# A change to a kernel

A Trainium2 kernel in Tile. Each change is traced through the code before it is run; then its result is given, and at the end why.

## The inputs

From the reference program:

~~~python
kernel_name = 'mk_cond_seq_d2_seqx_r4_95e627'
~~~

The reference program's inputs, by name, type and shape:

~~~text
x: float32 [4, 512, 288]
cond_1152: float32 [4, 288]
L0_cond_w_adaln: float32 [288, 1728]
L0_cond_b_adaln: float32 [1728]
L0_cond_w_qkv: float32 [288, 864]
L0_cond_b_qkv: float32 [864]
L0_cond_w_proj: float32 [288, 288]
L0_cond_b_proj: float32 [288]
L0_cond_w_gate: float32 [288, 4]
L0_cond_w1: float32 [4, 288, 1152]
L0_cond_b1: float32 [4, 1152]
L0_cond_w2: float32 [4, 1152, 288]
L0_cond_b2: float32 [4, 288]
L1_cond_P: float32 [288, 64]
L1_cond_W: float32 [2016, 288]
L1_cond_b: float32 [2016]
~~~

## The kernel

This version passes the check below. Parts that the changes do not touch are left out, as marked.

~~~python
import math
from contextlib import ExitStack
import concourse.bass as bass
import concourse.tile as tile
from concourse import mybir
from concourse.bass import ds, ts
from concourse.masks import make_identity
from concourse._compat import with_exitstack
F32 = mybir.dt.float32
I32 = mybir.dt.int32
AF = mybir.ActivationFunctionType
ALU = mybir.AluOpType
AX = mybir.AxisListType
PSUM = bass.MemoryType.PSUM
DRAM = bass.MemoryType.DRAM
P = 128
# ... lines 17 to 19 left out
SQUARINGS_FAST = 6
SQUARINGS = 20
TAYLOR = 16
HALVES = 2
# ... lines 24 to 27 left out
THETA2 = 4.0
# ... lines 29 to 52 left out
):
    nc = tc.nc
    B, N, C = x.shape
    CC = C // 3
    NK = 3
    NT = N // P
    TT = B * NT
    NG = w_qk.shape[2] // P
    NH = NG * 4
    E, _, H = w1.shape
    NF = H // P
    D = pT.shape[0]
    NV = br.shape[0]
    SCALE = float(HD) ** -0.5
    const = ctx.enter_context(tc.tile_pool(name="const", bufs=1))
    big = ctx.enter_context(tc.tile_pool(name="big", bufs=1))
    ident = const.tile([P, P], F32, name="ident")
# ... lines 70 to 89 left out
    A = big.tile([D, B, D], F32, name="A")
# ... lines 91 to 123 left out
    with tc.tile_pool(name="ada", bufs=1) as ada, tc.tile_pool(
# ... lines 125 to 170 left out
    with tc.tile_pool(name="skew", bufs=1, side="right") as skew, tc.tile_pool(
        name="ps_sk", bufs=1, space=PSUM
    ) as ps_sk:
# ... lines 174 to 183 left out
            pa = ps_sk.tile([B, QV], F32, tag="pa", name=f"pa{i}")
# ... lines 185 to 191 left out
        at = 0
# ... lines 193 to 196 left out
        um = skew.tile([D, B, D], F32, name="um")
        for b in range(B):
            nc.sync.dma_start(out=um[:, b, :], in_=up[b : b + 1])
        pt = ps_sk.tile([D, B, D], F32, name="pt")
# ... lines 201 to 204 left out
    with ExitStack() as s1:
# ... lines 206 to 208 left out
        small = s1.enter_context(tc.tile_pool(name="small", bufs=4))
        ps_s = s1.enter_context(tc.tile_pool(name="ps_s", bufs=1, space=PSUM))
        ps_av = s1.enter_context(tc.tile_pool(name="ps_av", bufs=1, space=PSUM))
        ps_m = s1.enter_context(tc.tile_pool(name="ps_m", bufs=3, space=PSUM))
# ... lines 213 to 236 left out
        def layernorm_T(b, which, dst):
# ... lines 238 to 255 left out
            for k in range(NK):
                pt = ps_m.tile([P, N], F32, tag="m", name=f"pt{which}{b}{k}")
# ... lines 258 to 453 left out
        for t, pr in STEPS:
# ... lines 455 to 475 left out
    with ExitStack() as s2:
        rot = s2.enter_context(tc.tile_pool(name="rot", bufs=1))
        rs2 = s2.enter_context(tc.tile_pool(name="rs2", bufs=2))
        hp = s2.enter_context(tc.tile_pool(name="hp", bufs=2))
        accp = s2.enter_context(tc.tile_pool(name="accp", bufs=1))
        fin = s2.enter_context(tc.tile_pool(name="fin", bufs=1))
        dram = s2.enter_context(tc.tile_pool(name="dram", bufs=1, space=DRAM))
        wexp2 = s2.enter_context(tc.tile_pool(name="wexp2", bufs=2))
        ps_q = s2.enter_context(tc.tile_pool(name="ps_q", bufs=1, space=PSUM))
        ps_h = s2.enter_context(tc.tile_pool(name="ps_h", bufs=3, space=PSUM))
        ps_o = s2.enter_context(tc.tile_pool(name="ps_o", bufs=3, space=PSUM))
        ps_f = s2.enter_context(tc.tile_pool(name="ps_f", bufs=1, space=PSUM))
        weights2 = [expert_weights2(0), expert_weights2(1)]
        pt = rot.tile([D, C], F32, name="pt")
# ... lines 490 to 497 left out
        uT = rot.tile([D, C], F32, name="uT")
# ... lines 499 to 507 left out
        def reflect(m, w, k, name):
            pr = rs2.tile([D, C], F32, tag="pr", name=f"pr{name}")
# ... lines 510 to 515 left out
        for j in range(D):
# ... lines 517 to 531 left out
            sq = rs2.tile([D, C], F32, tag="sq", name=f"sq{j}")
# ... lines 533 to 557 left out
        fs = rot.tile([D, B], F32, name="fs")
        for b in range(B):
            sq = rs2.tile([D, C], F32, tag="sq", name=f"sqa{b}")
# ... lines 561 to 569 left out
        pf = ps_q.tile([D, 512], F32, tag="q", name="pf")
        nc.tensor.matmul(pf[:, :B], ones, fs, start=True, stop=True)
        need = rot.tile([D, SQUARINGS, B], F32, name="need")
        nc.vector.tensor_copy(fs, pf[:, :B])
        shrink = rot.tile([D, B], F32, name="shrink")
        nc.vector.memset(shrink, 1.0)
        for k in range(SQUARINGS):
# ... lines 577 to 579 left out
            fk = rs2.tile([D, B], F32, tag="fk", name=f"fk{k}")
# ... lines 581 to 585 left out
        An = rot.tile([D, B, D], F32, name="An")
        nc.vector.tensor_scalar_mul(An, A, -1.0)
        I4 = rot.tile([D, B, D], F32, name="I4")
        for b in range(B):
            nc.gpsimd.tensor_copy(I4[:, b, :], ident[:D, :D])
        XY = rot.tile([D, 2, B, D], F32, name="XY")
        X, Y = XY[:, 0], XY[:, 1]
# ... lines 593 to 600 left out
        pa = ps_q.tile([D, B, D], F32, tag="q", name="pxt")
# ... lines 602 to 604 left out
        for k in range(SQUARINGS):
# ... lines 606 to 613 left out
            for i in range(2):
                nc.vector.copy_predicated(
                    XY[:, i],
                    need[:, k, :].bitcast(I32).unsqueeze(2).to_broadcast([D, B, D]),
                    pa[:, i],
                )
        nc.vector.tensor_sub(X, X, I4)
        for c0 in range(D - G, -1, -G):
# ... lines 622 to 626 left out
            for i in range(G - 1, -1, -1):
                j = c0 + i
                reflect(uT[:, j:], wl[:, i, i:n], kap[:, j : j + 1], f"b{j}")
        UR = rot.tile([CC, NK, B, D], F32, name="UR")
        for k in range(NK):
            pa = ps_q.tile([P, B, D], F32, tag="q", name=f"pu{k}")
            nc.tensor.matmul(
                pa[:CC].rearrange("p b d -> p (b d)"),
                uT[:, ts(k, CC)],
                X.rearrange("p b d -> p (b d)"),
# ... lines 637 to 639 left out
            nc.vector.tensor_copy(UR[:, k], pa[:CC])
        acc = accp.tile([P, TT, C], F32, name="acc")
        for b in range(B):
            pc = ps_f.tile([P, N], F32, tag="f", name=f"pc{b}")
            for t in range(NT):
                nc.tensor.transpose(pc[:E, ts(t, P)], cw[:, b * NT + t, :], ident)
            cwT = fin.tile([E, N], F32, tag="cwT", name=f"cwT{b}")
# ... lines 647 to 686 left out
        def finish(b):
# ... lines 688 to 691 left out
            xT = fin.tile([CC, NK, N], F32, tag="xT", name=f"xT{b}")
            for k in range(NK):
                pt = ps_f.tile([P, N], F32, tag="f", name=f"pxT{b}{k}")
                for t in range(NT):
                    nc.tensor.transpose(
                        pt[:CC, ts(t, P)], xs[:, b * NT + t, ds(k * CC, CC)], ident
                    )
                nc.vector.tensor_copy(xT[:, k, :], pt[:CC, :])
            pz = ps_f.tile([P, N], F32, tag="f", name=f"pz{b}")
            for k in range(NK):
                nc.tensor.matmul(
                    pz[:D, :],
                    UR[:, k, b, :],
# ... lines 705 to 708 left out
            zT = fin.tile([D, N], F32, tag="zT", name=f"zT{b}")
            nc.scalar.copy(zT, pz[:D, :])
            for t in range(NT):
                po = ps_o.tile([P, C], F32, tag="o", name=f"py{b}{t}")
                nc.tensor.matmul(po, zT[:, ts(t, P)], uT, start=True, stop=True)
# ... lines 714 to 753 left out
):
    nc = tc.nc
    B, N, C = x.shape
    CC = C // 3
    NK = 3
    NT = N // P
    TT = B * NT
    NG = w_qk.shape[2] // P
    NH = NG * 4
    E, _, H = w1.shape
    NF = H // P
    D = pT.shape[0]
    NV = br.shape[0]
    SCALE = float(HD) ** -0.5
# ... lines 768 to 776 left out
        )
    )
    const = ctx.enter_context(tc.tile_pool(name="const", bufs=1))
    big = ctx.enter_context(tc.tile_pool(name="big", bufs=1))
    ident = const.tile([P, P], F32, name="ident")
    make_identity(nc, ident)
# ... lines 783 to 794 stand in the diff
    slots = [dram.tile([SLOTS, ROW], F32, name=f"slots{h}") for h in range(HALVES)]
    chosen = [
        dram.tile([B * N // HALVES * 2, C], F32, name=f"chosen{h}")
        for h in range(HALVES)
    ]
    brow = [const.tile([P, E + 1], I32, name=f"brow{h}") for h in range(HALVES)]
    b1r = const.tile([P, HALVES, E, NF], F32, name="b1r")
# ... lines 802 to 830 left out
    ps_m = ctx.enter_context(tc.tile_pool(name="ps_m", bufs=2, space=PSUM))
    third, banks = [], [0]
    def bank(shape, name):
        banks[0] += 1
        if third and banks[0] % 3 == 0:
            return third[0].tile(shape, F32, tag="n", name=name)
        return ps_m.tile(shape, F32, tag="m", name=name)
    rt = ctx.enter_context(tc.tile_pool(name="rt", bufs=1))
    small = ctx.enter_context(tc.tile_pool(name="small", bufs=4))
    rot = ctx.enter_context(tc.tile_pool(name="rot", bufs=1))
    rs2 = ctx.enter_context(tc.tile_pool(name="rs2", bufs=2))
    wp = rt.tile([P, NG, C], F32, name="wp")
    modrow = rt.tile([P, 2, B, C], F32, name="modrow")
    with ExitStack() as s1:
# ... lines 845 to 859 left out
        bqk = const.tile([P, 2, NG], F32, name="bqk")
# ... lines 861 to 867 left out
        wqk = wat.tile([CC, NK, 2, NG * P], F32, name="wqk")
# ... lines 869 to 886 left out
        pt = rot.tile([D, C], F32, name="pt")
        nc.sync.dma_start(out=pt, in_=pT)
# ... lines 889 to 900 left out
        def shift_scale():
            pm = bank([P, 2, NK, B], "pm")
            for i in range(2):
# ... lines 904 to 912 left out
                nc.vector.scalar_tensor_tensor(
                    modT[:, i],
                    pm[:CC, i],
                    float(i),
                    badT[:, i, :].unsqueeze(2).to_broadcast([CC, NK, B]),
# ... lines 918 to 936 left out
        nc.gpsimd.affine_select(
            out=below,
            in_=below,
            compare_op=ALU.is_gt,
# ... lines 941 to 945 left out
        every = const.tile([P, P], F32, name="every")
        nc.gpsimd.memset(every, 1.0)
        behind = const.tile([D, D], F32, name="behind")
        nc.gpsimd.memset(behind, 1.0)
        nc.gpsimd.affine_select(
            out=behind,
            in_=behind,
            compare_op=ALU.is_gt,
# ... lines 954 to 958 left out
        nc.gpsimd.memset(norms, 0.0)
        nextslot = const.tile([P, HALVES, E], F32, name="nextslot")
        lastslot = const.tile([P, HALVES, E], F32, name="lastslot")
# ... lines 962 to 965 left out
        for e in range(E):
            nc.gpsimd.memset(bounds[:, 0, :, e : e + 1], float(FIRST[e]))
            nc.gpsimd.memset(bounds[:, 1, :, e : e + 1], float(FIRST[e] + CAPS[e]))
            nc.gpsimd.memset(expert[:, :, e : e + 1], float(e))
            nc.gpsimd.memset(ranks[:, e, :], float(e))
            nc.gpsimd.memset(tie[:, e : e + 1], float(E - 1 - e))
        token2i = const.tile([P, TT // HALVES], I32, name="token2i")
        nc.gpsimd.iota(
            token2i, pattern=[[2 * P, TT // HALVES]], base=0, channel_multiplier=2
        )
        token2 = const.tile([P, TT // HALVES], F32, name="token2")
        nc.gpsimd.tensor_copy(token2, token2i)
        rank = const.tile([P, NT, E], F32, name="rank")
        for e in range(E):
            nc.gpsimd.memset(rank[:, :, e : e + 1], float(E - e))
# ... lines 981 to 1005 left out
        def modulate_T(b, which, xh, k, dst):
            pt = bank([P, N], f"pt{which}{b}{k}")
            for t in range(NT):
                nc.tensor.transpose(
                    pt[:CC, ts(t, P)], xh[:, t, ds(k * CC, CC)], ident
                )
            nc.scalar.activation(
                dst[:, k, :],
                pt[:CC, :],
# ... lines 1015 to 1018 left out
        def clear_slots():
            def clear(h, i):
                nc.gpsimd.dma_start(out=slots[h][ts(i, P), :], in_=empty)
            return [
                lambda h=h, i=i: clear(h, i)
                for h in range(HALVES)
# ... lines 1025 to 1027 left out
        def gate_vectors():
            rows = small.tile([P, C], F32, tag="og", name="wgrows", bufs=2)[:E]
            wgd = dram.tile([E, C], F32, name="wgd")
            def turn():
                pw = bank([P, N], "pwg")
                for k in range(NK):
                    nc.tensor.transpose(
                        pw[:E, ts(k, CC)], wgT[:, k, :], ident[:CC, :CC]
                    )
                nc.vector.tensor_copy(rows, pw[:E, :C])
# ... lines 1038 to 1044 left out
        def other_modulation():
# ... lines 1046 to 1048 left out
            def product():
                pr = bank([P, N], "pr")
                for k in range(NK):
                    for i in range(4):
                        nc.tensor.matmul(
                            pr[ts(i, HQ), :C],
                            scp[:, k, :],
                            wadb[:, k, ts(i, C)],
                            start=(k == 0),
                            stop=(k == NK - 1),
                        )
                nc.vector.tensor_add(rows, pr[:, :C], badr)
                one = rows[2 * HQ : 3 * HQ, :]
                nc.vector.tensor_scalar_add(one, one, 1.0)
            def spread():
                for i in range(4):
                    nc.gpsimd.dma_start(out=mdr[i], in_=rows[i * HQ : i * HQ + B, :])
                    nc.gpsimd.dma_start(out=to[i], in_=mdr[i].partition_broadcast(P))
            return [product, spread]
        def skew_matrices(between):
# ... lines 1069 to 1075 stand in the diff
            row = skew.tile([P, width], F32, name="row")
            def loads():
                for i in range(4):
                    nc.gpsimd.dma_start(
                        out=wr[:, :, ts(i, width)],
# ... lines 1081 to 1087 stand in the diff
                        out=brs[i * HQ : i * HQ + B, :],
                        in_=br[ts(i, width)].partition_broadcast(B),
                    )
            def product():
                pa = bank([P, N], "pa")
                for k in range(NK):
                    for i in range(4):
                        nc.tensor.matmul(
                            pa[ts(i, HQ), :width],
                            scp[:, k, :],
                            wr[:, k, ts(i, width)],
                            start=(k == 0),
                            stop=(k == NK - 1),
                        )
                nc.vector.tensor_add(row, pa[:, :width], brs)
            def stores(i, half):
                at, count = 0, 0
                for r in range(D - 1):
                    n = D - 1 - r
                    lo, hi = max(at, i * width), min(at + n, (i + 1) * width)
                    count += lo < hi
                    if lo < hi and count % 2 == half:
                        nc.sync.dma_start(
                            out=udr[r, :, ds(r + 1 + lo - at, hi - lo)],
                            in_=row[i * HQ : i * HQ + B, ds(lo - i * width, hi - lo)],
# ... lines 1113 to 1129 stand in the diff
            return (
                [loads]
                + between
                + [product]
                + [lambda i=i: stores(i // 2, i % 2) for i in range(8)]
                + [load]
                + idle * 2
                + [last]
            )
# ... lines 1139 to 1160 stand in the diff
                        0.5,
                        A[:, b, :],
                        ALU.mult,
                        ALU.mult,
                        accum_out=fs[:, b : b + 1],
# ... lines 1166 to 1194 stand in the diff
                    pw[:, i], product(f"pw{i}", An, pw[:, i - 1])
                )
            def horner(i):
                m = XY[:, i % 2]
                c = [1.0 / math.factorial(DEG * i + j) for j in range(DEG + 1)]
# ... lines 1200 to 1206 stand in the diff
                    )
                if top:
                    nc.vector.scalar_tensor_tensor(
                        m, pw[:, DEG - 1], c[DEG], m, ALU.mult, ALU.add
                    )
# ... lines 1212 to 1235 stand in the diff
                + [lambda i=i: power(i) for i in range(1, DEG)]
                + [lambda i=i: horner(i) for i in range(TAYLOR // DEG - 1, -1, -1)]
                + [turn]
                + [lambda k=k: square(k) for k in range(SQUARINGS_FAST)]
                + [last]
            )
        def triangular():
# ... lines 1243 to 1248 left out
            R = rot.tile([D, D], F32, name="R")
            Y = rot.tile([D, C], F32, name="Y")
            I = ident[:D, :D]
            def first():
# ... lines 1253 to 1257 left out
                nc.vector.tensor_reduce(
                    size, pt, AX.X, ALU.max, apply_absolute_value=True
# ... lines 1260 to 1262 left out
                nc.vector.tensor_scalar_mul(pt, pt, size)
            def reflect(m, w, k, rows, name):
                pr = rs2.tile([D, C], F32, tag="pr", name=f"pr{name}")
                u = rs2.tile([D, 1], F32, tag="u", name=f"u{name}")
                n = w.shape[-1]
                nc.vector.scalar_tensor_tensor(
                    pr[rows, :n], m, k, w, ALU.mult, ALU.mult, accum_out=u[rows, :]
# ... lines 1270 to 1273 left out
            def root2(s, t, u, tq):
                nc.vector.tensor_scalar(
                    u.bitcast(I32), t.bitcast(I32), 1, None, ALU.logical_shift_right
                )
                nc.vector.tensor_scalar(
                    s.bitcast(I32), u.bitcast(I32), 0x1EBD1DF5, None, ALU.add
# ... lines 1280 to 1284 left out
            def column(j):
# ... lines 1286 to 1290 left out
                for o in range(o0, D, HQ):
                    nc.vector.stream_shuffle(
                        wj[o : o + HQ, j:], pt[o0 : o0 + HQ, j:], [j % HQ] * HQ
                    )
                a, nsig = wjs[rows, j + 1 : j + 2], wjs[rows, j : j + 1]
                sq = rs2.tile([D, C], F32, tag="pr", name=f"sq{j}")
# ... lines 1297 to 1301 left out
                nc.vector.scalar_tensor_tensor(
                    sq[rows, : n - 1],
# ... lines 1304 to 1322 left out
                if j < D - 1:
                    nc.vector.tensor_mul(km, k, behind[rows, j : j + 1])
                    reflect(pt[rows, j:], wj[rows, j:], km, rows, f"f{j}")
            def ws():
# ... lines 1327 to 1330 left out
                nc.vector.tensor_add(tri, sns, pt[:, :D])
                nc.vector.tensor_mul(tri, tri, I)
                nc.vector.tensor_mul(pt[:, :D], pt[:, :D], below[:D, :D])
                nc.vector.tensor_add(pt[:, :D], pt[:, :D], tri)
            def turned():
                pa = bank([P, N], "pwt")
                for k in range(NK):
                    nc.tensor.transpose(pa[:CC, ts(k, D)], pt[:, ts(k, CC)], I)
                nc.scalar.copy(WT.rearrange("p k d -> p (k d)"), pa[:CC, : NK * D])
            def gram():
                pa = bank([P, N], "pg")
# ... lines 1342 to 1352 left out
                nc.vector.tensor_add(R, NN[:, 0], I)
            def other():
                pa = bank([P, N], "pnt")
                nc.tensor.transpose(pa[:D, :D], NN[:, 0], I)
                nc.vector.tensor_copy(NN[:, 1], pa[:D, :D])
            def power(i):
                if i > 1:
                    pr = bank([P, N], f"pR{i}")
                    nc.tensor.matmul(pr[:D, :D], NN[:, 1], R, start=True, stop=True)
                if i < 6:
                    pa = bank([P, N], f"pN{i}")
# ... lines 1364 to 1368 left out
                        NN.rearrange("p i d -> p (i d)"), pa[:D, : 2 * D]
                    )
                if i > 1:
                    nc.vector.tensor_add(R, R, pr[:D, :D])
            def half():
                pa = bank([P, N], "pY")
# ... lines 1375 to 1383 stand in the diff
                    rows = slice(i * D, (i + 1) * D)
                    nc.tensor.matmul(
                        pa[rows, :C], pt[:, :D], Y, start=True, stop=True
                    )
                    nc.vector.tensor_add(
                        uT[rows, :D], pa[rows, :D], ident[rows, rows]
                    )
                nc.vector.tensor_copy(uT[:, D:], pa[:, D:C])
# ... lines 1392 to 1398 left out
        def begin(b):
# ... lines 1400 to 1405 left out
            def values(t):
                pv = bank([P, C], f"pv{b}{t}")
# ... lines 1408 to 1426 left out
        def project(n):
            b, g = divmod(n, NG)
            qk = a2.tile([P, 2, N], F32, tag="qk", name=f"qk{n}")
            qks[n] = qk
            def product(i):
                hT = hTs[b]
                pq = bank([P, N], f"pq{n}{i}")
                for k in range(NK):
                    nc.tensor.matmul(
                        pq,
                        wqk[:, k, i, ts(g, P)],
                        hT[:, k, :],
                        start=(k == 0),
                        stop=(k == NK - 1),
                    )
                nc.scalar.activation(
                    qk[:, i, :], pq, AF.Identity, bias=bqk[:, i, g : g + 1]
                )
            return [lambda i=i: product(i) for i in range(2)]
# ... lines 1446 to 1463 left out
        def gather(n, t, es):
            b, g = divmod(n, NG)
# ... lines 1466 to 1475 left out
        def normalize(n):
            b, g = divmod(n, NG)
            if g == 0:
                oTs[b] = rt.tile([P, NG, N], F32, tag="oT", name=f"oT{b}")
# ... lines 1480 to 1490 left out
            def reciprocals():
                nc.vector.reciprocal(den[:, 1, :], den[:, 0, :])
                nc.vector.tensor_reduce(stat[:, :, n : n + 1], den, AX.X, ALU.add)
# ... lines 1494 to 1510 left out
        def merge(b):
            def tile_of(t):
                po = bank([P, C], f"po{b}{t}")
                for g in range(NG):
                    nc.tensor.matmul(
# ... lines 1516 to 1519 left out
                        stop=(g == NG - 1),
# ... lines 1521 to 1526 left out
        def route(b):
            xr = rt.tile([P, NT, ROW], F32, tag="xr", name=f"xr{b}", bufs=B // HALVES)
            parts = statistics(b, 1)
            def norm():
                xh = normalized(b, 1, *parts)
                for t in range(NT):
                    nc.gpsimd.tensor_tensor(
                        xh[:, t, :], xh[:, t, :], modrow[:, 1, b, :], ALU.mult
                    )
                    nc.gpsimd.tensor_tensor(
# ... lines 1537 to 1543 stand in the diff
        def scatter_next():
            if scatters:
                scatters.pop(0)()
        def choose(b, xr):
            h, b1 = divmod(b, BH)
            tiles = ds(b1 * NT, NT)
# ... lines 1550 to 1553 left out
                    small.tile([P, TH, E], F32, tag="both", name=f"both{h}", bufs=2),
                    small.tile([P, TH + 1, E], F32, tag="sums", name=f"sums{h}", bufs=2),
# ... lines 1556 to 1562 left out
            def logits(t):
                for e in range(E):
                    pr = small.tile([P, C], F32, tag="og", name=f"pl{b}{t}{e}", bufs=2)
                    nc.vector.scalar_tensor_tensor(
                        pr,
# ... lines 1568 to 1574 left out
            def weights_of():
                def top(i, eq):
                    m = small.tile([P, NT], F32, tag=f"m{i}", name=f"m{i}{b}")
                    nc.vector.tensor_reduce(m, lg, AX.X, ALU.max)
                    nc.vector.tensor_tensor(
                        eq, lg, m.unsqueeze(2).to_broadcast([P, NT, E]), ALU.is_equal
# ... lines 1581 to 1583 left out
                    nc.vector.tensor_reduce(first, eq, AX.X, ALU.max)
                    nc.vector.tensor_tensor(
                        eq, eq, first.unsqueeze(2).to_broadcast([P, NT, E]), ALU.is_equal
# ... lines 1587 to 1596 left out
            def choices():
# ... lines 1598 to 1602 left out
                nc.vector.tensor_tensor(
                    raw[:, tiles, 1, :],
                    k2,
                    token2[:, tiles].unsqueeze(2).to_broadcast([P, NT, E]),
                    ALU.add,
                )
            def gates_of():
# ... lines 1610 to 1616 left out
                nc.vector.tensor_tensor(
                    cb, k1, g1.unsqueeze(2).to_broadcast([P, NT, E]), ALU.mult
                )
                nc.vector.tensor_tensor(
                    kg, k2, g2.unsqueeze(2).to_broadcast([P, NT, E]), ALU.mult
                )
                nc.vector.tensor_add(cb, cb, kg)
            def ranks_of():
                pc = bank([P, N], f"pc{h}")
# ... lines 1626 to 1633 left out
                nc.tensor.matmul(
                    pc[:, : TH * E],
                    every,
# ... lines 1637 to 1640 left out
                nc.tensor.matmul(pn, every, sums[:, TH, :], start=True, stop=True)
# ... lines 1642 to 1648 left out
                nc.vector.scalar_tensor_tensor(
                    size, pos[:, TH, :], float(E), tie, ALU.mult, ALU.add
                )
                more = square("more")
                nc.vector.tensor_tensor(
                    more,
                    size.unsqueeze(1).to_broadcast([P, E, E]),
                    size.unsqueeze(2).to_broadcast([P, E, E]),
                    ALU.is_gt,
                )
                nc.vector.tensor_reduce(size, more, AX.X, ALU.add)
                has = square("has")
                nc.vector.tensor_tensor(
                    has, ranks, size.unsqueeze(1).to_broadcast([P, E, E]), ALU.is_equal
                )
                nc.vector.tensor_mul(more, has, expert)
                number = small.tile([P, E + 1], F32, tag="number", name=f"number{h}", bufs=1)
                nc.vector.tensor_reduce(number[:, :E], more, AX.X, ALU.add)
# ... lines 1667 to 1673 left out
                nc.vector.tensor_tensor(
                    ends_,
                    bounds,
                    has.rearrange("p r e -> p e r").unsqueeze(1).to_broadcast([P, 2, E, E]),
# ... lines 1678 to 1680 left out
                nc.vector.tensor_reduce(first_last, ends_, AX.X, ALU.add)
# ... lines 1682 to 1684 left out
            def by_rank():
                has = kept[2]
                of = small.tile([P, TH * 2, E, E], F32, tag="of", name=f"of{h}", bufs=1)
                nc.vector.tensor_tensor(
                    of,
                    raw.rearrange("p t k e -> p (t k) e")
                    .unsqueeze(2)
                    .to_broadcast([P, TH * 2, E, E]),
                    has.unsqueeze(1).to_broadcast([P, TH * 2, E, E]),
                    ALU.mult,
                )
                for i, xr_ in enumerate(xrs):
                    nc.vector.tensor_reduce(
# ... lines 1698 to 1701 left out
                        AX.X,
# ... lines 1703 to 1705 left out
                nc.vector.tensor_tensor(
                    bias,
                    b1s.rearrange("p e f -> p f e")
                    .unsqueeze(1)
# ... lines 1710 to 1780 left out
        def take_slots(i, xg):
# ... lines 1782 to 1792 left out
            def ends():
                for to, at in ((weight, 3 * P), (place, 3 * P + E)):
                    if r == 1:
                        nc.scalar.copy(to[:, : n - 1], xg[:, : n - 1, at + r])
                        for half in range(2):
                            part = ts(half, P // 2)
                            nc.scalar.copy(
                                to[part, n - 1 : n], xg[part, n - 1, at + r + half : at + r + half + 1]
                            )
                    else:
                        nc.scalar.copy(to[:, :n], xg[:, :n, at + r])
                if r == 2:
                    nc.scalar.copy(xgT[:, :, :64], shared[h][0])
            def transpose(t):
                pt = bank([P, NK, P], f"pt{i}{t}")
                for k in range(NK):
                    nc.tensor.transpose(pt[:, k, :], xg[:, t, ts(k, P)], ident)
                nc.scalar.copy(xgT[:, :, ds(t * P + (64 if r == 2 else 0), P)], pt)
                if r == 1 and t == n - 1:
                    nc.scalar.copy(shared[h][0], pt[:, :, 64:])
# ... lines 1813 to 1815 left out
        def skew():
# ... lines 1817 to 1825 left out
        def prefetch():
            wxs.append(
                ctx.enter_context(tc.tile_pool(name="wx", bufs=1, side="right"))
            )
        clears = clear_slots()
        def clear():
            for _ in range(HALVES * SLOTS // P // 4):
                clears.pop(0)()
        vectors = gate_vectors()
        beside = [lambda: None] + other_modulation() + [skew, prefetch]
# ... lines 1836 to 1871 left out
        for n in range(NN):
            b, g = divmod(n, NG)
            if g == 0:
                steps = {(i, t): [] for i in range(NG) for t in range(NT)}
                for i in range(NG):
# ... lines 1877 to 1931 left out
    with ExitStack() as s2:
# ... lines 1933 to 1940 left out
        fin = s2.enter_context(tc.tile_pool(name="fin", bufs=1))
        weights2 = [expert_weights2(0)]
        def second_bias(i, at):
            b2s = hp.tile([P, C], F32, tag="b2s", name=f"b2s{i}{at}", bufs=2)
            nc.gpsimd.indirect_dma_start(
                out=b2s,
                out_offset=None,
                in_=b2,
                in_offset=bass.IndirectOffsetOnAxis(
                    ap=brow[i // E][:, at : at + 1], axis=0
                ),
                bounds_check=E - 1,
                oob_is_err=False,
            )
            return b2s
# ... lines 1956 to 1968 stand in the diff
        def hidden(i):
            h, r = divmod(i, E)
            xgT = taken[i][2]
            w1s, w1r = weights[i]
            SB = CAPS[r] // NB
            hm = hp.tile([P, NF, CAPS[0]], F32, tag="hm", name=f"hm{i}", bufs=1)
            for f0 in range(0, NF, 2):
                phs = []
# ... lines 1977 to 2012 left out
        def outputs(i):
# ... lines 2014 to 2032 left out
            for t, weight, place, b2s, parts in tiles:
# ... lines 2034 to 2050 left out
                nc.gpsimd.indirect_dma_start(
# ... lines 2052 to 2057 left out
                    bounds_check=B * N // HALVES * 2 - 1,
# ... lines 2059 to 2061 left out
        def finish(pairs):
            st = {}
            def load(i):
                h, r = divmod(i, TT // HALVES // 2)
                yc = fin.tile([P, 2, 2, C], F32, tag="yc", name=f"yc{i}", bufs=2)
# ... lines 2067 to 2073 left out
            def add(i):
# ... lines 2075 to 2077 left out
                nc.vector.tensor_mul(
                    m, m, gates[:, 1, 2 * i // NT, :].unsqueeze(1).to_broadcast([P, 2, C])
                )
                nc.vector.tensor_add(xi, xi, m)
            def turn(i):
                xT = fin.tile([CC, NK, 2, P], F32, tag="xT", name=f"xT{i}", bufs=2)
                for j in range(2):
                    pt = bank([P, NK, P], f"pxT{i}{j}")
                    for k in range(NK):
                        nc.tensor.transpose(
                            pt[:CC, k, :], xs[:, 2 * i + j, ds(k * CC, CC)], ident
                        )
                    nc.scalar.copy(xT[:, :, j, :], pt[:CC])
                st[i] = xT
            def project_(i):
                pz = bank([P, P], f"pz{i}")
                for k in range(NK):
                    for j in range(2):
                        nc.tensor.matmul(
                            pz[ts(j, D), :],
                            UR[:, k, 2 * i // NT, :],
# ... lines 2099 to 2102 left out
                zT = fin.tile([P, P], F32, tag="zT", name=f"zT{i}", bufs=2)
                nc.scalar.copy(zT, pz)
                st[i] = zT
            def store(i):
                py = bank_pair(f"py{i}")
                for j in range(2):
                    nc.tensor.matmul(
                        py[:, j, :C],
                        st[i][ts(j, D), :],
                        uT[ts(j, D), :],
# ... lines 2113 to 2128 left out
        def all_fit():
            fit = fin.tile([P, 2, B * NG], F32, name="fit")
            for i, limit in enumerate((1.0e30, 1.0e20)):
                nc.vector.tensor_scalar(fit[:, i, :], stat[:, i, :], limit, None, ALU.is_lt)
            fits = fin.tile([P, 3], F32, name="fits")
            nc.vector.tensor_reduce(
                fits[:, 0:1], fit.rearrange("p i n -> p (i n)"), AX.X, ALU.add
            )
            room = fin.tile([P, HALVES, E], F32, name="room")
            nc.vector.tensor_tensor(
                room,
                nextslot,
                lastslot,
                ALU.is_le,
            )
# ... lines 2144 to 2150 stand in the diff
            nc.vector.tensor_reduce(fits[:, 2:3], small_, AX.X, ALU.add)
            nc.vector.tensor_add(fits[:, 0:1], fits[:, 0:1], fits[:, 1:2])
            nc.vector.tensor_add(fits[:, 0:1], fits[:, 0:1], fits[:, 2:3])
            pf = bank([P, N], "pfit")
            nc.tensor.matmul(
                pf[:1, :1], fits[:, 0:1], every[:, 0:1], start=True, stop=True
            )
# ... lines 2158 to 2164 stand in the diff
        hms, second = {}, {}
        half0 = finish(list(range(TT // HALVES // 2)))
        def last_routing():
            norm, l0, l1, top, choices, ratio, *picks = route(B - 1)
            rest[:0] = [column, norm, column, l0, l1, top, choices, ratio, column, *picks]
        ROUTING = 13
        rest = [*last_merge, last_routing] + [column] * (len(chain) - 4)
        ends = basis + [None, all_fit, subspace, None] + [lambda: next(half0, None)] * (TT // HALVES // 2 + 4)
        steps = HALVES * (E * NF + SLOTS // P)
        rest += [None] * (steps - ROUTING - len(rest) - len(ends)) + ends
        for i in range(HALVES * E):
            r = i % E
            second[i] = [second_bias(i, at) for at in ((r, E) if r == 2 else (r,))]
            for m, _ in enumerate(hidden(i)):
                if m == 1 and i + 1 < HALVES * E:
# ... lines 2180 to 2183 left out
            if i + 1 < HALVES * E:
# ... lines 2185 to 2187 left out
            for m, _ in enumerate(outputs(i)):
                if i + 1 < HALVES * E:
# ... lines 2190 to 2195 left out
            if i + 1 < HALVES * E:
# ... lines 2197 to 2200 left out
        for _ in finish(list(range(TT // HALVES // 2, TT // 2))):
            pass
def kernel_body(tc, *args):
    nc = tc.nc
    with tc.tile_pool(name="flagp", bufs=1) as flagp:
        flag = flagp.tile([1, 1], I32, name="flag")
# ... lines 2207 to 2230 left out
    C = 288
# ... lines 2232 to 2279 left out
~~~

## The check

Each version is built for the chip and then run in the instruction-level simulator with its race detector on. The run must end, and the outputs must be finite and agree with the reference within bounds. A version can fail by a data race, a semaphore race, a deadlock, NaN or inf, wrong values, a read of memory that it has not written, or a refusal by the build. The simulator fills memory that was never written with NaN and refuses most reads of bytes that still belong to an earlier tile. Tile gives a tile its slot at its first write; tiles of one tag take their slots in the order in which the code first writes them, while other ready work may be reordered; a deadlock over slots is found when the kernel is built.

## Change 1, to the kernel above

~~~diff
--- before.py
+++ after.py
@@ -783,12 +783,13 @@
     neghalf = const.tile([P, NT], F32, name="neghalf")
     nc.gpsimd.memset(neghalf, -0.5)
     xs = big.tile([P, TT, C], F32, name="xs")
-    A = big.tile([D, B, D], F32, name="A")
+    BH = B // 2
+    A = big.tile([2 * D, BH, D], F32, name="A")
     uT = big.tile([2 * D, C], F32, name="uT")
     UR = big.tile([CC, NK, B, D], F32, name="UR")
     stat = big.tile([P, 2, B * NG], F32, name="stat")
-    norms = big.tile([P, B + 1], F32, name="norms")
-    XY = big.tile([D, 2, B, D], F32, name="XY")
+    norms = big.tile([P, BH + 1], F32, name="norms")
+    XY = big.tile([2 * D, 2, BH, D], F32, name="XY")
     modT = big.tile([CC, 2, NK, B], F32, name="modT")
     gates = big.tile([P, 2, B, C], F32, name="gates")
     dram = ctx.enter_context(tc.tile_pool(name="dram", bufs=1, space=DRAM))
@@ -1069,7 +1070,7 @@
             width = NV // 4
             right.close()
             skew = right.enter_context(tc.tile_pool(name="skew", bufs=1, side="right"))
-            um = skew.tile([D, B, D], F32, name="um")
+            um = skew.tile([2 * D, BH, D], F32, name="um")
             udr = dram.tile([D, B, D], F32, name="udr")
             wr = skew.tile([CC, NK, NV], F32, name="wr")
             brs = skew.tile([P, width], F32, name="brs")
@@ -1081,7 +1082,10 @@
                         in_=wrT[:, ts(i, width)].rearrange("(k p) f -> p k f", p=CC),
                     )
                 nc.gpsimd.memset(um, 0.0)
-                nc.gpsimd.dma_start(out=udr, in_=um)
+                for h in range(2):
+                    nc.gpsimd.dma_start(
+                        out=udr[:, ts(h, BH), :], in_=um[ts(h, D), :, :]
+                    )
                 nc.gpsimd.memset(brs, 0.0)
                 for i in range(4):
                     nc.gpsimd.dma_start(
@@ -1113,17 +1117,24 @@
                         )
                     at += n
             def load():
-                nc.sync.dma_start(out=um, in_=udr)
+                for h in range(2):
+                    nc.sync.dma_start(out=um[ts(h, D), :, :], in_=udr[:, ts(h, BH), :])
             def last():
                 pt = bank([P, N], "ptA")
-                for b in range(B):
-                    nc.tensor.transpose(
-                        pt[:D, ts(b, D)], um[:, b, :], ident[:D, :D]
-                    )
+                for b in range(BH):
+                    for h in range(2):
+                        at = ts(h, D)
+                        nc.tensor.matmul(
+                            pt[at, ts(b, D)],
+                            um[at, b, :],
+                            ident[at, at],
+                            start=True,
+                            stop=True,
+                        )
                 nc.vector.tensor_sub(
                     A.rearrange("p b d -> p (b d)"),
                     um.rearrange("p b d -> p (b d)"),
-                    pt[:D, : B * D],
+                    pt[:, : BH * D],
                 )
                 right.close()
             idle = [lambda: None]
@@ -1139,22 +1150,24 @@
         def rotations():
             right.close()
             ep = right.enter_context(tc.tile_pool(name="ep", bufs=1, side="right"))
-            fs = ep.tile([D, B], F32, name="fs")
-            need = ep.tile([D, SQUARINGS_FAST, B], F32, name="need")
-            shrink = ep.tile([D, B], F32, name="shrink")
-            I4 = ep.tile([D, B, D], F32, name="I4")
-            pw = ep.tile([D, 4, B, D], F32, name="pw")
-            An = ep.tile([D, B, D], F32, name="An")
+            fs = ep.tile([P, BH], F32, name="fs")
+            need = ep.tile([P, SQUARINGS_FAST, BH], F32, name="need")
+            shrink = ep.tile([P, BH], F32, name="shrink")
+            I2 = ep.tile([P, BH, D], F32, name="I2")
+            pw = ep.tile([P, 4, BH, D], F32, name="pw")
+            An = ep.tile([P, BH, D], F32, name="An")
             X, Y = XY[:, 0], XY[:, 1]
             DEG = 4
             def flat(m):
                 return m.rearrange("p b d -> p (b d)")
             def norm():
-                nc.vector.tensor_copy(
-                    I4, ident[:D, :D].unsqueeze(1).to_broadcast([D, B, D])
-                )
-                for b in range(B):
-                    sq = ep.tile([D, C], F32, tag="pr", name=f"sqa{b}")
+                for h in range(2):
+                    at = ts(h, D)
+                    nc.vector.tensor_copy(
+                        I2[at], ident[at, at].unsqueeze(1).to_broadcast([D, BH, D])
+                    )
+                for b in range(BH):
+                    sq = ep.tile([P, C], F32, tag="pr", name=f"sqa{b}")
                     nc.vector.scalar_tensor_tensor(
                         sq[:, :D],
                         A[:, b, :],
@@ -1166,29 +1179,41 @@
                     )
             def levels():
                 pf = bank([P, N], "pf")
-                nc.tensor.matmul(pf[:D, :B], every[:D, :D], fs, start=True, stop=True)
-                nc.vector.tensor_copy(norms[:D, :B], pf[:D, :B])
+                for h in range(2):
+                    at = ts(h, D)
+                    nc.tensor.matmul(
+                        pf[at, :BH], every[at, at], fs[at, :], start=True, stop=True
+                    )
+                nc.vector.tensor_copy(norms[:, :BH], pf[:, :BH])
                 nc.vector.memset(shrink, 1.0)
                 for k in range(SQUARINGS_FAST):
                     nc.vector.tensor_scalar(
-                        need[:, k, :], norms[:D, :B], THETA2 * 4.0**k, None, ALU.is_gt
-                    )
-                    fk = ep.tile([D, B], F32, tag="fk", name=f"fk{k}")
+                        need[:, k, :], norms[:, :BH], THETA2 * 4.0**k, None, ALU.is_gt
+                    )
+                    fk = ep.tile([P, BH], F32, tag="fk", name=f"fk{k}")
                     nc.vector.tensor_scalar(
                         fk, need[:, k, :], -0.5, 1.0, ALU.mult, ALU.add
                     )
                     nc.vector.tensor_mul(shrink, shrink, fk)
                 nc.vector.tensor_tensor(
-                    pw[:, 0], A, shrink.unsqueeze(2).to_broadcast([D, B, D]), ALU.mult
+                    pw[:, 0], A, shrink.unsqueeze(2).to_broadcast([P, BH, D]), ALU.mult
                 )
                 nc.vector.tensor_scalar_mul(An, pw[:, 0], -1.0)
+            def each(out_, lhsT, rhs):
+                for b in range(BH):
+                    for h in range(2):
+                        at = ts(h, D)
+                        nc.tensor.matmul(
+                            out_[at, b, :],
+                            lhsT[at, b, :],
+                            rhs[at, b, :],
+                            start=True,
+                            stop=True,
+                        )
             def product(name, lhsT, rhs):
                 pa = bank([P, N], name=name)
-                pa = pa[:D, : B * D].rearrange("p (b d) -> p b d", b=B)
-                for b in range(B):
-                    nc.tensor.matmul(
-                        pa[:, b, :], lhsT[:, b, :], rhs[:, b, :], start=True, stop=True
-                    )
+                pa = pa[:, : BH * D].rearrange("p (b d) -> p b d", b=BH)
+                each(pa, lhsT, rhs)
                 return pa
             def power(i):
                 nc.vector.tensor_copy(
@@ -1200,7 +1225,7 @@
                 top = i == TAYLOR // DEG - 1
                 if not top:
                     pa = product(f"ph{i}", pw[:, DEG - 1], XY[:, (i + 1) % 2])
-                nc.vector.tensor_scalar_mul(m, I4, c[0])
+                nc.vector.tensor_scalar_mul(m, I2, c[0])
                 for j in range(1, DEG):
                     nc.vector.scalar_tensor_tensor(
                         m, pw[:, j - 1], c[j], m, ALU.mult, ALU.add
@@ -1212,24 +1237,19 @@
                 else:
                     nc.vector.tensor_add(m, pa, m)
             def turn():
-                pa = bank([P, N], "pxt")
-                for b in range(B):
-                    nc.tensor.transpose(pa[:D, ts(b, D)], X[:, b, :], ident[:D, :D])
-                nc.vector.tensor_copy(flat(Y), pa[:D, : B * D])
+                nc.vector.tensor_copy(Y, product("pxt", X, I2))
             def square(k):
-                pa = bank([D, 2, B, D], f"psq{k}")
-                for b in range(B):
-                    nc.tensor.matmul(
-                        pa[:, 0, b, :], Y[:, b, :], X[:, b, :], start=True, stop=True
-                    )
-                    nc.tensor.matmul(
-                        pa[:, 1, b, :], X[:, b, :], Y[:, b, :], start=True, stop=True
-                    )
-                mask = need[:, k, :].bitcast(I32).unsqueeze(2).to_broadcast([D, B, D])
+                pa = bank([P, 2, BH, D], f"psq{k}")
+                mask = need[:, k, :].bitcast(I32).unsqueeze(2).to_broadcast([P, BH, D])
+                each(pa[:, 0], Y, X)
+                more = k + 1 < SQUARINGS_FAST
+                if more:
+                    each(pa[:, 1], X, Y)
                 nc.vector.copy_predicated(X, mask, pa[:, 0])
-                nc.vector.copy_predicated(Y, mask, pa[:, 1])
+                if more:
+                    nc.vector.copy_predicated(Y, mask, pa[:, 1])
             def last():
-                nc.vector.tensor_sub(X, X, I4)
+                nc.vector.tensor_sub(X, X, I2)
                 right.close()
             return (
                 [norm, levels]
@@ -1375,9 +1395,9 @@
                 nc.tensor.matmul(pa[:D, :C], R, pt, start=True, stop=True)
                 nc.vector.tensor_scalar_mul(Y, pa[:D, :C], kd)
                 nc.vector.tensor_reduce(
-                    norms[:D, B:], R, AX.X, ALU.max, apply_absolute_value=True
-                )
-                nc.vector.tensor_scalar_mul(norms[:D, B:], norms[:D, B:], 64.0)
+                    norms[:D, BH:], R, AX.X, ALU.max, apply_absolute_value=True
+                )
+                nc.vector.tensor_scalar_mul(norms[:D, BH:], norms[:D, BH:], 64.0)
             def whole():
                 pa = bank([P, N], "pU")
                 for i in range(2):
@@ -1537,7 +1557,6 @@
                         xr[:, t, :C], xh[:, t, :], modrow[:, 0, b, :], ALU.add
                     )
             return [norm] + choose(b, xr)
-        BH = B // HALVES
         TH = BH * NT
         halves = {}
         scatters = []
@@ -1956,13 +1975,14 @@
         def subspace():
             for k in range(NK):
                 pa = bank([P, N], f"pu{k}")
-                nc.tensor.matmul(
-                    pa[:CC, : B * D],
-                    uT[:D, ts(k, CC)],
-                    XY[:, 0].rearrange("p b d -> p (b d)"),
-                    start=True,
-                    stop=True,
-                )
+                for h in range(2):
+                    nc.tensor.matmul(
+                        pa[:CC, ts(h, BH * D)],
+                        uT[ts(h, D), ts(k, CC)],
+                        XY[ts(h, D), 0].rearrange("p b d -> p (b d)"),
+                        start=True,
+                        stop=True,
+                    )
                 nc.vector.tensor_copy(
                     UR[:, k].rearrange("p b d -> p (b d)"), pa[:CC, : B * D]
                 )
@@ -2144,7 +2164,7 @@
             nc.vector.tensor_reduce(
                 fits[:, 1:2], room.rearrange("p h e -> p (h e)"), AX.X, ALU.add
             )
-            small_ = fin.tile([P, B + 1], F32, name="small_")
+            small_ = fin.tile([P, BH + 1], F32, name="small_")
             nc.vector.tensor_scalar(
                 small_, norms, THETA2 * 4.0**SQUARINGS_FAST, None, ALU.is_le
             )
@@ -2158,7 +2178,7 @@
             nc.vector.tensor_scalar(
                 flag,
                 pf[:1, :1],
-                float(P * (2 * B * NG + HALVES * E + B + 1)) - 0.5,
+                float(P * (2 * B * NG + HALVES * E + BH + 1)) - 0.5,
                 None,
                 ALU.is_lt,
             )
~~~

### Trace

1. Diff hunks in order.
 - `BH = B // 2`; `A`, `XY`, `norms` reshaped from D rows to 2*D rows with BH batches (pool `big`).
 - `um` becomes [2*D, BH, D]; the zeroing of `udr` is split into two DMAs.
 - `load` becomes two DMAs on `nc.sync`.
 - `last` in `skew_matrices`: transposes become K=D matmuls at `at = ts(h, D)` into bank `ptA`.
 - `rotations`: `fs`, `need`, `shrink`, `I2`, `pw`, `An`, `sq`, `fk` on P rows; `levels`, new `each`, `product`, `turn`, `square` use PSUM banks `pf`, `p*`, `pxt`, `psq`.
 - `half`: the size column of `norms` moves to BH.
 - The later `BH = B // HALVES` is removed.
 - `subspace`: two matmuls per k into bank `pu{k}`.
 - `small_` and the flag threshold use BH + 1.

2. Sizes. `zT` is [P, P] and is copied from `pz`, written at `pz[ts(j, D), :]` for j = 0, 1, so 2*D = 128 and D = 64. The old `bank([D, 2, B, D])` had to fit 512 fp32, so B is at most 4. HALVES = 2 makes the old and new BH equal. Take B = 4, BH = 2. The new definition runs before every closure that uses it. `A` falls from 4*64*4 = 1024 bytes per partition to 512, and `XY`, `um`, `pw`, `An` halve too, so space only shrinks.

3. Is `udr` laid out right? `um[ts(h, D), :, :]` is [64, 2, 64] and `udr[:, ts(h, BH), :]` is [64, 2, 64]; h=0 covers b 0,1 and h=1 covers b 2,3. The memset of `um` covers all 128 rows before both DMAs read it. `stores` still writes `udr[r, :, ...]` for all four b. Partition steps lie in dim 0 only. `load` puts b = 2h + b' at rows 64h to 64h+63. Tile draws the dependencies through `udr`. This closes.

4. Does the new `last` give the transpose? For h=1, b=0: lhsT `um[64:128, 0, :]`, rhs `ident[64:128, 64:128]`, an identity, out `pt[64:128, 0:64]`, which is um.T times I. All four (b, h) blocks fill `pt[:, :128]`, the whole region read by `tensor_sub`. Every start=True group is one matmul, so a later clearing of bits harms no sum. `A` is fully written on 128 rows.

5. Can the h=0 and h=1 matmuls collide in PSUM? h=0 uses array rows 0-63 and output partitions 0-63; h=1 uses rows 64-127 and output partitions 64-127. They are different row tiles in one bank, but output quadrants {0,1} and {2,3} are disjoint. The Trainium skill's PSUM page gives the measured collision as two row tiles of one tiling mode in one bank × quadrant, and says different quadrants of one bank may be accessed together. By that rule `last`, `levels` and `each` are clear. A stricter per-bank reading, which a quoted vendor sentence supports, would fault them already. This is left as a weak risk.

6. `norm` and `levels`. `I2[at]` is written for h=0 and 1 from `ident[at, at]`, so all 128 rows hold a block identity. `fs[:, b:b+1]` for b=0,1 covers both columns on P rows. `every[at, at]` is 64x64 ones, so `pf[at, :2]` holds each half's sums. `pf[:, :BH]` is fully written before the copy. `need`, `shrink` and `fk` have shapes [P, 2]. Closed.

7. The products. `each` at b=1, h=1 takes `lhsT[64:128, 1, :]` and `rhs[64:128, 1, :]`, the same start partition for both, and out at 64: legal. `An` is -A and A is skew, so An.T @ pw is A times pw. `turn` computes X.T @ I2, which is the transpose, into `Y` through a DVE copy. `square(0)`: `each(pa[:, 0], Y, X)` is X @ X, and `pa[:, 1]` is X.T @ Y. For k=5, `more` is false: `pa[:, 1]` is neither written nor read, and `Y` is not needed by the printed `last`. No unwritten read arises. `pa` of [P, 2, 2, 64] is 256 fp32, within one bank.

8. The flag. `norms` is memset to 0.0 on all P rows; columns 0 and 1 are then written on P rows, and column `BH:` on rows 0-63, leaving zeros below. `small_` is [P, 3]. When everything fits, the count is P*(2*B*NG + HALVES*E + BH + 1), matching the new threshold. Closed.

9. `subspace`, values. k=0, h=0: lhsT `uT[0:64, 0:CC]`, rhs `XY[0:64, 0]` flattened to 128 columns, out `pa[:CC, 0:128]`. h=1: lhsT `uT[64:128, 0:CC]`, rhs `XY[64:128, 0]`, out `pa[:CC, 128:256]`. `uT`'s lower copy is written by `whole` with `ident[rows, rows]` and `uT[:, D:]`. Columns 128:256 are b = 2, 3, the order of `UR[:, k]`. Arithmetic is right. Start=True of h=1 clears bits but not the data of h=0.

10. `subspace`, placement. Do these two writes meet in one bank × quadrant? CC = C//3 = 96 with C = 288, so both outputs span partitions 0-95: quadrants 0, 1, 2 in both. `pa` is one bank of [P, N]. h=0 occupies row tile 0-63 and h=1 row tile 64-127, of one tiling mode. Nothing stands between them: they are adjacent on TensorE, and the DVE copy comes after both.

11. Is queue order enough? The tensor engine page says matmuls in distinct row groups run concurrently, starting about 4 ns apart. The PSUM page states that two TensorE writes from different row tiles of one tiling mode into one bank × quadrant raise `PSUM_COLLISION` at four or more fp32 columns, disjoint columns being no protection in its general account. Here each writes 128 columns. Tile gives two TensorE instructions queue order only, which does not cover row tiles. No semaphore can be expected between h=0 and h=1.

12. Comparison with other row-split code. `store` multiplies `st[i][ts(j, D), :]` by `uT[ts(j, D), :]`, the same two row tiles into a full partition span, and writes `py[:, j, :C]` from `bank_pair`. With C = 288, two such rows are 576 fp32, more than a bank, so a pair gives each j its own bank. The body of `bank_pair` is not printed. `whole` writes two column tiles from rows 0-63 alone. The old `subspace` had a single matmul from rows 0-63. So the printed code nowhere else puts two row tiles on the same quadrants of one bank. The pattern repeats for k = 0, 1, 2.

13. Weighing. Data layout, shapes, the flag count and initialisation close. The fault is in `subspace`: h=0 and h=1 write quadrants 0-2 of bank `pu{k}` from different row tiles with nothing ordering them. It holds on every schedule that issues them back to back. Whether the diagonal tiles of `each` are also flagged does not change the class. The forecast is a PSUM bank conflict reported as a race, with some chance that the detector does not model row tiles.

Verdict before the run: it fails with a data race (chance of passing: 23 in 100).

### Result

The version failed with a data race.

~~~text
PsumBankConflict: PSUM bank conflict (core 0): PE WRITE(pu0_6260) and the earlier PE WRITE(pu0_6260) both use PSUM bank 5, partitions 0-31, and nothing orders them: the earlier instruction is PE instruction #1740 and engine PE is only synchronized with PE instructions through #1724. PSUM collision: two Tensor Engine matmuls from different row tiles (stationary operands at SBUF partitions 0 and 64, tiling mode 64x128) write the same PSUM bank quadrant (partitions 0-95 and 0-95) without ordering. The PE array runs different row tiles of one tiling mode concurrently; on trn2 this is NRT error 1004 (PSUM_COLLISION) at 4 or more fp32 columns per matmul and silently wrong sums at 1-2 columns.
Prior Instruction I-6261 :  PE Matmult out=[dt.float32@pu0_6260_set:[[512, 96], [1, 128]]] in=[dt.float32@XY_80_set:[[256, 64], [1, 128]], dt.float32@uT_76_set:[[288, 64], [1, 96]]] start_tensor_calc=True stop_tensor_calc=True tile_size=(64, 128) tile_position=(0, 0) 
Current Instruction I-6262 :  PE Matmult out=[dt.float32@pu0_6260_set+128:[[512, 96], [1, 128]]] in=[dt.float32@XY_80_set+16384:[[256, 64], [1, 128]], dt.float32@uT_76_set+18432:[[288, 64], [1, 96]]] start_tensor_calc=True stop_tensor_calc=True tile_size=(64, 128) tile_position=(64, 0)  update:S[PE_49]+=2
~~~

## Trying a fix

Steps 10 and 11 found it: `PE WRITE(pu0_6260)` twice in bank 5, stationary `uT` rows 0 and 64, both on partitions 0-95, unordered. A repair can give each row tile of `subspace` its own PSUM tile, keeping the split halves.

~~~diff
--- before.py
+++ after.py
@@ -1975,8 +1975,8 @@
         def subspace():
             for k in range(NK):
-                pa = bank([P, N], f"pu{k}")
                 for h in range(2):
+                    pa = bank([P, N], f"pu{k}{h}")
                     nc.tensor.matmul(
-                        pa[:CC, ts(h, BH * D)],
+                        pa[:CC, : BH * D],
                         uT[ts(h, D), ts(k, CC)],
                         XY[ts(h, D), 0].rearrange("p b d -> p (b d)"),
@@ -1984,7 +1984,8 @@
                         stop=True,
                     )
-                nc.vector.tensor_copy(
-                    UR[:, k].rearrange("p b d -> p (b d)"), pa[:CC, : B * D]
-                )
+                    nc.vector.tensor_copy(
+                        UR[:, k, ts(h, BH), :].rearrange("p b d -> p (b d)"),
+                        pa[:CC, : BH * D],
+                    )
         def hidden(i):
             h, r = divmod(i, E)
~~~

Two live tiles never share a bank, and a reused slot waits for its copy, so the two row tiles cannot meet. Each copy fills its own b range of `UR`. `bank` is called six times instead of three, which leaves its count modulo 3 unchanged afterwards, and each tile is copied out before the next is written, so a slot deadlock is unlikely. A fault in the later `finish` or flag code could still appear, but the trace closed their arithmetic. Chance of passing: 88 in 100.

The patched version passed the check.

The run confirms that separate tiles end the collision for the checker; the patched version was not run on a chip. The patch cures the fault, and both halves of the split stay. It gives up one copy per k for two.

"each tile is copied out before the next is written" is true only of code order: the next matmul waits for a copy only where it reuses that slot. "the trace closed their arithmetic" is true of the flag (step 8) but not of `finish`: step 12 looked only at the banks that `store` writes.

## Why change 1 failed

The deciding rule stands on the Trainium skill's PSUM page: different row tiles of one tiling mode may not write one bank × quadrant at once, and software must order them. Before the change, each bank here took a single matmul from one row tile, `uT[:D, ts(k, CC)]`, so no second writer existed.

A chip would be harmed too: the page gives error 1004 at 4 or more fp32 columns per matmul, and each matmul here writes 128.

The trace in hindsight. The forecast was right, and steps 10 and 11 decided it.

Step 1 is false in that `norms` was reshaped from D rows: it had P rows before and after, and only its columns went from B + 1 to BH + 1. Step 6 is false in that `need` has shape [P, 2]: the tile is `[P, SQUARINGS_FAST, BH]`, and only the slice `need[:, k, :]` is [P, 2]. Neither slip bears on the fault.

Step 7 is false in "`An` is -A": the code has `nc.vector.tensor_scalar_mul(An, pw[:, 0], -1.0)`, minus the shrunken A; the product is still a power of that scaled matrix.

Step 12 rested in part on the unprinted body of `bank_pair`.

The doubt about `each`, `last` and `levels` (step 5) is settled for the checker: the patched version keeps them and passes. For a chip it rests on the PSUM page's disjoint-quadrant rule. The doubt whether the detector models row tiles is settled: it does.

To carry over. When a matmul is split over operands at different start partitions, check whether the outputs share a PSUM bank and quadrant. Where they do, disjoint columns and PE queue order do not protect two row tiles of one tiling mode: give each its own bank, put them in disjoint quadrants, or make the second wait for the first.
